# A change to a kernel

A Trainium2 kernel in raw Bass. Each change is traced through the code before it is run; then its result is given, and at the end why.

## The inputs

From the reference program:

~~~python
kernel_name = 'mk_adaln_d2_jaxref_r4_6d753e'
~~~

The reference program's inputs, by name, type and shape:

~~~text
L0_attn_X: float32 [2, 2048, 256]
L0_attn_W_q: float32 [256, 256]
L0_attn_W_k: float32 [256, 256]
L0_attn_W_v: float32 [256, 256]
L0_attn_W_o: float32 [256, 256]
L0_ffn_gate_w: float32 [8, 256]
L0_ffn_expert_w: float32 [8, 256, 256]
L0_c: float32 [2, 256]
L0_wmod: float32 [256, 1536]
L1_attn_key: float32 [512, 4, 256]
L1_attn_value: float32 [512, 4, 256]
L1_attn_u_w: float32 [512, 256]
L1_attn_u_b: float32 [512]
L1_attn_v_w: float32 [512, 256]
L1_attn_v_b: float32 [512]
L1_attn_o_w: float32 [256, 512]
L1_attn_o_b: float32 [256]
L1_attn_pos: float32 [8, 511]
L1_attn_zero: float32 [8, 1]
L1_attn_neg: float32 [8, 511]
L1_ffn_ln_w: float32 [256]
L1_ffn_Wg: float32 [256, 8]
L1_ffn_bg: float32 [8]
L1_ffn_W1a: float32 [8, 256, 1024]
L1_ffn_b1a: float32 [8, 1024]
L1_ffn_W1b: float32 [8, 256, 1024]
L1_ffn_b1b: float32 [8, 1024]
L1_ffn_W2: float32 [8, 1024, 256]
L1_ffn_b2: float32 [8, 256]
L1_c: float32 [2, 256]
L1_wmod: float32 [256, 1536]
~~~

## The kernel

This version passes the check below. Parts that the changes do not touch are left out, as marked.

~~~python
from contextlib import ExitStack
import numpy as np
import concourse.bass as bass
from concourse import mybir
F32 = mybir.dt.float32
BF16 = mybir.dt.bfloat16
I32 = mybir.dt.int32
U32 = mybir.dt.uint32
F32R = mybir.dt.float32r
ACT = mybir.ActivationFunctionType
ALU = mybir.AluOpType
AX = mybir.AxisListType
B, T, D = 2, 2048, 256
NTOK = B * T
P = 128
KT = D // P
CH = 512
TPC = CH // P
NCH = NTOK // CH
CPS = T // CH
NT = NTOK // P
# ... lines 22 to 37 left out
ST = 512
SPT = ST // P
HT = ST // 2
# ... lines 41 to 43 left out
SIZES = [ST, ST, HT, ST, ST, HT, ST, HT] * 3
NTILES = len(SIZES)
# ... lines 46 to 55 stand in the diff
class Count:
    def __init__(self, engine, sem, start=0):
        self.engine, self.sem, self.start, self.n = engine, sem, start, 0
    def add(self, instruction):
        instruction.then_inc(self.sem, 1)
        self.n += 1
    def wait(self):
        self.engine.wait_ge(self.sem, self.start + self.n)
    def step(self, instruction):
        self.add(instruction)
        self.wait()
# ... lines 67 to 70 left out
class Mem:
    of_stage, cleared = [], []
    def __init__(self, nc, stack):
        self.nc, self.stack = nc, stack
    def sb(self, name, shape, dt=F32):
        return self.stack.enter_context(self.nc.sbuf_tensor(name, shape, dt))
    def ps(self, name, shape, dt=F32):
        return self.stack.enter_context(self.nc.psum_tensor(name, shape, dt))
    def sem(self, name):
        taken = self.nc.alloc_semaphore(name)
        Mem.of_stage.append(taken)
        return taken
SA, CA, GA, SB_, CB, GB = range(6)
def guard_gates(nc, mods, own, sign, mag):
    for which in (GA, GB):
# ... lines 86 to 88 left out
        own.step(nc.vector.scalar_tensor_tensor(out=mag, in0=gate, scalar=-1.0, in1=gate,
                                                op0=ALU.mult, op1=ALU.max))
        own.step(nc.vector.tensor_scalar(mag, mag, 0.25, None, ALU.max))
        own.step(nc.vector.scalar_tensor_tensor(out=gate, in0=sign, scalar=-1.0, in1=mag,
                                                op0=ALU.add, op1=ALU.mult))
# ... lines 94 to 102 left out
    own.step(nc.vector.scalar_tensor_tensor(out=spread, in0=spread, scalar=0.25, in1=spread, op0=ALU.mult, op1=ALU.mult))
# ... lines 104 to 111 left out
    own.step(nc.vector.scalar_tensor_tensor(out=k.spread[:, :], in0=k.spread[:, :], scalar=0.25, in1=k.spread[:, :],
                                            op0=ALU.mult, op1=ALU.mult))
# ... lines 114 to 130 left out
def load_scores_rows(engine, k, s, qa, ka, loaded, groups=range(len(Q_PARTS))):
    for g in groups:
        qp, kp = Q_PARTS[g], K_PARTS[g]
        for dst, qk, part in ((qa, 0, qp), (ka, 1, kp)):
# ... lines 135 to 148 left out
        last = nc.tensor.matmul(out[:, hh, 0:width], qa[0:QROWS, hd, q0:q0 + P], ka[0:QROWS, hd, bank * CH:bank * CH + width],
                                start=True, stop=bank < c)
# ... lines 151 to 198 left out
        def rows_of(i):
            return slice(i * TPC, (i + 1) * TPC)
# ... lines 201 to 245 left out
                def add(i, qk):
                    pool.wait_ge(qk_taken, 4 * i + 2 * qk + 2)
                    if not first(i):
                        pool.wait_ge(last_part, 2 * i + qk - 1)
                    nc.gpsimd.tensor_tensor(rem[:, qk, :, :], rot[:, qk, 0, :, :], rot[:, qk, 1, :, :],
                                            ALU.add).then_inc(rot_ready, 1)
# ... lines 252 to 479 left out
def attention(nc, a, k):
    with ExitStack() as stack:
# ... lines 482 to 505 left out
        ones_set, own, recip_ready = m.sem("ones_set"), m.sem("b_own"), m.sem("recip_ready")
# ... lines 507 to 514 stand in the diff
        LOADS = 2 * len(Q_PARTS) + 1
# ... lines 516 to 604 left out
        with nc.Block(no_gpsimd_drain=True) as block:
            @block.gpsimd
            def _(pool):
# ... lines 608 to 612 left out
                def mask(s, n):
                    c, j = units[n]
                    lo = (j - TPC * c) * P
                    for h in range(HG):
                        pool.wait_ge(probs_ready, HG * (UNITS * s + n) + h + 1)
                        block_ = probs[:, (UNITS * s + n) % NPROBS, h, lo:lo + P]
                        last = nc.gpsimd.affine_select(block_, block_, pattern=[[1, P]], compare_op=ALU.is_ge, fill=0.0, base=0,
                                                       channel_multiplier=-1)
# ... lines 621 to 627 stand in the diff
                        if diag_no[n] == 2 * TPC - 1:
                            if s == 0:
                                pool.wait_ge(diag_masked, 2 * TPC)
                                for n1 in range(1, NBUF):
                                    nc.gpsimd.memset(ka[n1][QROWS:QROWS + SPLIT, :, :], 1.0).then_inc(ones_set, 1)
# ... lines 633 to 636 left out
            def _(sp):
                def place(s, buf, c):
                    n = CPS * s + c
                    sp.wait_ge(max_rows_ready, n + 1)
                    for o in range(SPLIT):
# ... lines 642 to 648 stand in the diff
                            clear_slots(at(PER_STAGE * (s - 1) + n // 3, CLEAR, CLEAR))
# ... lines 650 to 659 stand in the diff
            @block.tensor
            def _(pe):
                def maximum(s, buf, u, at_bank):
                    maximum_products(nc, k, qa[buf], ka[buf], u, p_m[:, at_bank, :, :]).then_inc(k.max_scores, 1)
                def scores(s, buf, n, h, more):
                    c, j = units[n]
                    lo = max(0, j - TPC * c) * P
# ... lines 667 to 671 left out
                def values(s, buf, n):
                    c, j = units[n]
                    lo = max(0, j - TPC * c) * P
# ... lines 675 to 856 left out
        gated = m.sb("o_gated", [P, TPC, D])
# ... lines 858 to 860 left out
        x_loaded = [m.sem(f"o_x_loaded{n}") for n in range(2)]
# ... lines 862 to 867 left out
        def rows_of(i):
            return slice(i * TPC, (i + 1) * TPC)
        with nc.Block() as block:
            @block.sync
            def _(sp):
                def load(i):
                    sp.dma_start(xin[:, i % 2, :, :],
                                 a["x"][i * CH:(i + 1) * CH, :].rearrange("(u p) d -> p u d", p=P)).then_inc(x_loaded[i % 2], 16)
                sp.dma_start(w[:, :, :], a["woT"].rearrange("(k p) n -> p k n", p=P)).then_inc(w_loaded, 16)
                load(0)
                load(1)
                sp.dma_start(ew.cT[:, :, :], a["cT1"]).then_inc(c_loaded, 16)
                sp.dma_start(ew.raw_gate[:, :, :], a["gateT"].rearrange("(k p) n -> p k n", p=P)).then_inc(e_loaded, 16)
                sp.dma_start(ew.iota[:, :], a["iota8"]).then_inc(e_loaded, 16)
                sp.dma_start(ew.raw[:, :, :], a["expertT"].rearrange("(k p) n -> p k n", p=P)).then_inc(e_loaded, 16)
                sp.dma_start(ew.wm[:, :, :], a["wmod1"].rearrange("(k p) n -> p k n", p=P)).then_inc(e_loaded, 16)
                clear_last_stage(sp)
                for i in range(2, NCH):
                    sp.wait_ge(x1_ready, i - 1)
                    load(i)
                sp.wait_ge(e_loaded, 16 * E_LOADS)
            @block.gpsimd
            def _(pool):
                pool.wait_ge(e_high, 1)
                nc.gpsimd.tensor_tensor(ew.gate[:, LO, :, :], ew.raw_gate[:, :, :], ew.gate[:, HI, :, :],
                                        ALU.subtract).then_inc(e_ready, 1)
                for bank in range(BANKS):
                    pool.wait_ge(e_high, bank + 2)
                    nc.gpsimd.tensor_tensor(ew.bank(ew.w[:, LO, :, :], bank), ew.bank(ew.raw, bank), ew.bank(ew.w[:, HI, :, :], bank),
                                            ALU.subtract).then_inc(e_ready, 1)
                pool.wait_ge(e_ready, 1 + BANKS)
# ... lines 899 to 949 left out
            def _(dve):
                nc.vector.memset(ew.ones[:, :], 1.0).then_inc(ones_set, 1)
                dve.wait_ge(ones_set, 1)
                dve.wait_ge(c_ready, 1)
                for kt in range(KT):
                    for b in range(B):
                        nc.vector.tensor_scalar(ew.cb[:, kt, b, :], ew.ones[:, :], ew.silu_c[:, kt, b:b + 1], None, ALU.mult
                                                ).then_inc(cb_ready, 1)
                for i in range(NCH):
                    dve.wait_ge(product, i + 1)
                    nc.vector.tensor_tensor(gated[:, :, :], p_o[:, i % 2, :, :], k.mod(0, i // CPS, GA),
                                            ALU.mult).then_inc(scaled, 1)
                    dve.wait_ge(x_loaded[i % 2], 16 * (i // 2 + 1))
                    dve.wait_ge(scaled, i + 1)
                    nc.vector.tensor_tensor(k.x[:, rows_of(i), :], gated[:, :, :], xin[:, i % 2, :, :], ALU.add).then_inc(x1_ready, 1)
                    dve.wait_ge(x1_ready, i + 1)
                    row_stats(nc, k, i)
def top1_experts(nc, a, k, ew):
    EPB = E0 // BANKS
    HALF = E0 // 2
    with ExitStack() as stack:
# ... lines 971 to 985 left out
        paired, half_ready, summed = m.sem("c_paired"), m.sem("c_half_ready"), m.sem("c_summed")
        own = m.sem("c_own")
# ... lines 988 to 998 left out
        with nc.Block() as block:
            @block.sync
            def _(sp):
                clear_last_stage(sp)
# ... lines 1003 to 1097 left out
            def _(dve):
# ... lines 1099 to 1144 left out
                aggregate(nc, Count(dve, own), k).then_inc(k.ve_ready, 1)
# ... lines 1146 to 1151 left out
                dve.wait_ge(mod_copied, len(halves))
# ... lines 1153 to 1159 stand in the diff
        wo = m.sb("w_o1", [P, FB1, D])
# ... lines 1161 to 1166 left out
        token_no = table[:, 2 * NTILES + 3 * E1:2 * NTILES + 3 * E1 + NT]
# ... lines 1168 to 1177 left out
        xn_all, row_ids = xn_rows[:, :, 0:D], xn_rows[:, :, D:SW]
# ... lines 1179 to 1184 left out
        best = m.sb("r_best", [P, 2, CPS, PAIR])
        same, rest = m.sb("r_same", [P, PAIR, E1]), m.sb("r_rest", [P, PAIR, E1])
        first_at, slot = m.sb("r_first_at", [P, PAIR]), m.sb("r_slot", [P, PAIR])
# ... lines 1188 to 1195 stand in the diff
        base = m.sb("r_base", [P, 2, E1])
        lone_from, lone_lin = m.sb("r_lone_from", [P, 1]), m.sb("r_lone_lin", [P, NTILES])
# ... lines 1198 to 1216 left out
        y_built, g_ready, product, taken, x3_ready = (m.sem("d_" + n) for n in ("y_built", "g_ready", "product", "taken", "x3_ready"))
        ve_ready, rstd_ready = m.sem("l_ve_ready"), m.sem("l_rstd_ready")
        n_ready, n_squared, n_ms, n_rms = m.sem("l_n_ready"), m.sem("l_n_squared"), m.sem("l_n_ms"), m.sem("l_n_rms")
# ... lines 1220 to 1226 stand in the diff
        LAST = CPS - 1
# ... lines 1228 to 1235 left out
        def rows_of(j):
            i = (j % B) * CPS + j // B
            return slice(i * TPC, (i + 1) * TPC)
        def row(tile, j, u):
# ... lines 1240 to 1242 left out
        with nc.Block(no_gpsimd_drain=True) as block:
            @block.sync
            def _(sp):
                sp.dma_start(ob_all[:, :], a["o_b"].partition_broadcast(P)).then_inc(small_loaded, 16)
                sp.dma_start(w[:, :, :], a["w_uv"].rearrange("(k p) n -> p k n", p=P)).then_inc(w_loaded, 16)
                sp.dma_start(bias[:, :], a["b_uv"]).then_inc(w_loaded, 16)
                sp.dma_start(toep[:, :, :], a["toep"]).then_inc(w_loaded, 16)
                sp.dma_start(wo[:, :, :], a["o_wT"].rearrange("(f p) n -> p f n", p=P)).then_inc(w_loaded, 16)
                sp.dma_start(ln_all[:, :], a["ln_w"].partition_broadcast(P)).then_inc(small_loaded, 16)
                sp.dma_start(w_l[:, :, :], a["Wg"].rearrange("(k p) n -> p k n", p=P)).then_inc(small_loaded, 16)
                sp.dma_start(b_l[:, :], a["bg"].partition_broadcast(P)).then_inc(small_loaded, 16)
                for dst, src in ((iota, "iota8"), (later, "before"), (ones, "ones"), (table, "tile_table")):
                    sp.dma_start(dst[:, :], a[src]).then_inc(route_loaded, 16)
                clear_last_stage(sp)
# ... lines 1257 to 1262 stand in the diff
                    pool.wait_ge(h_ms, j + 1)
                    nc.gpsimd.tensor_tensor(rms[:, 0, j % 2, :], ms[:, 0, j % 2, :], half[:, :], ALU.pow).then_inc(h_rms, 1)
                def bias_rows(j):
# ... lines 1266 to 1268 left out
                    rows = h[:, j // B % 2, j % B, :, :]
                    nc.gpsimd.tensor_tensor(rows, rows, ob_all[:, :].unsqueeze(1).to_broadcast([P, TPC, D]), ALU.add).then_inc(biased, 1)
                def deviation(j):
                    pool.wait_ge(ve_ready, j + 1)
                    nc.gpsimd.tensor_tensor(k.rstd[:, rows_of(j)], k.ve[:, rows_of(j)], k.neghalf[:, 0:TPC], ALU.pow).then_inc(rstd_ready, 1)
                def inverse_root(j):
                    pool.wait_ge(n_ms, j + 1)
                    nc.gpsimd.tensor_tensor(rms[:, 1, j % 2, :], ms[:, 1, j % 2, :], k.neghalf[:, 0:TPC], ALU.pow).then_inc(n_rms, 1)
                def scatter(g, lo, hi):
                    c, n0, n1 = groups[g]
                    size = (n1 - n0) * TPC
                    for s in range(lo, hi):
# ... lines 1281 to 1283 left out
                        pool.indirect_dma_start(out=k.x_slots[:, :],
                                                out_offset=bass.IndirectOffsetOnAxis(ap=k.slots[:, q, t:t + 1], axis=0),
                                                in_=xn_rows[:, t, :], in_offset=None).then_inc(scattered, 16)
                pool.wait_ge(ve_all, 1)
                nc.gpsimd.tensor_tensor(k.rstd[:, :], k.ve[:, :], k.neghalf[:, :], ALU.pow).then_inc(rstd_all, 1)
# ... lines 1289 to 1324 left out
            def _(act):
# ... lines 1326 to 1409 left out
                square_n(2 * LAST + 1)
# ... lines 1411 to 1418 stand in the diff
                    if which == 1:
                        pe.wait_ge(xn_ready, TPC * (j + 1))
                    else:
                        pe.wait_ge(weighed, j + 1)
# ... lines 1423 to 1508 left out
            def _(dve):
                c_own = Count(dve, own)
                def tt(out, x, y, op):
                    c_own.step(nc.vector.tensor_tensor(out, x, y, op))
                def ts(out, x, s1, s2, op1, op2=None):
                    if op2 is None:
                        c_own.step(nc.vector.tensor_scalar(out, x, s1, None, op1))
                    else:
                        c_own.step(nc.vector.tensor_scalar(out, x, s1, s2, op1, op2))
# ... lines 1518 to 1545 left out
                def weigh(j):
                    if j == 0:
                        dve.wait_ge(small_loaded, 16 * SMALL_LOADS)
                    dve.wait_ge(gn_ready, TPC * (j + 1))
                    rows = xn_all[:, rows_of(j), :]
                    nc.vector.tensor_tensor(rows, rows, ln_all[:, :].unsqueeze(1).to_broadcast([P, TPC, D]),
                                            ALU.mult).then_inc(weighed, 1)
# ... lines 1553 to 1600 left out
                def take_logits(j):
                    dve.wait_ge(logit_psum, j + 1 if j >= 2 * LAST else B * (j // B + 1))
                    nc.vector.tensor_tensor(logits[:, j // B % 2, j % B * TPC:(j % B + 1) * TPC, :], p_logits(j),
                                            b_l[:, :].unsqueeze(1).to_broadcast([P, TPC, E1]), ALU.add).then_inc(logits_taken, 1)
                def choose(g):
                    c, n0, n1 = groups[g]
                    size, lo, hi = (n1 - n0) * TPC, n0 * TPC, n1 * TPC
# ... lines 1608 to 1610 left out
                    dve.wait_ge(logits_taken, B * c + n1)
                    iota_all = iota[:, :].unsqueeze(1).to_broadcast([P, size, E1])
                    for q in range(2):
# ... lines 1614 to 1624 left out
                        if q == 0:
                            c_own.step(nc.vector.scalar_tensor_tensor(out=rest[:, 0:size, :], in0=onehot[:, 0, 0:size, :], scalar=MASKED,
# ... lines 1627 to 1632 stand in the diff
                    tt(cum[:, (g + 1) % 2, :], cum[:, g % 2, :], some[:, :], ALU.add)
                def place(g):
                    c, n0, n1 = groups[g]
# ... lines 1636 to 1640 left out
                    for q in range(2):
                        tt(same[:, 0:size, :], onehot[:, q, 0:size, :], run[:, 0:size, :], ALU.mult)
                        c_own.step(nc.vector.tensor_reduce(out=slot[:, 0:size], in_=same[:, 0:size, :], op=ALU.add, axis=AX.X))
# ... lines 1644 to 1657 stand in the diff
# ... lines 1658 to 1664 left out
                c_own.wait()
# ... lines 1666 to 1708 left out
                weigh(2 * LAST + 1)
# ... lines 1710 to 1719 stand in the diff
                ts(nhalf[:, :], count[:, :], float(HT - 1), None, ALU.add)
# ... lines 1721 to 1755 left out
                tt(owns[:, 0, :, :], owns[:, 0, :, :], owns[:, 1, :, :], ALU.add)
                tt(owns[:, 0, :, :], owns[:, 0, :, :], region_no.unsqueeze(1).to_broadcast([P, NTILES, E1]), ALU.mult)
# ... lines 1758 to 1764 stand in the diff
        NHID = LAG + 1
# ... lines 1766 to 1769 left out
# ... lines 1770 to 1777 stand in the diff
# ... lines 1778 to 1782 left out
        x_loaded = m.sem("f_x_loaded")
# ... lines 1784 to 1788 left out
# ... lines 1789 to 1801 stand in the diff
# ... lines 1802 to 1807 left out
        def last_tile(t):
            return t == NTILES - 1
        with nc.Block(no_gpsimd_drain=True) as block:
            @block.sync
            def _(sp):
# ... lines 1813 to 1831 left out
                def load(t):
# ... lines 1833 to 1839 stand in the diff
# ... lines 1840 to 1853 left out
                    if t >= 2:
                        sp.wait_ge(y_ready, t - 1)
# ... lines 1856 to 1916 left out
            def _(act):
                def round_x(t):
                    act.wait_ge(turned, t + 1)
                    nc.scalar.activation(xT[:, t % 2, HI, :, 0:SIZES[t]], p_t[:, :, 0:SIZES[t]], ACT.Copy).then_inc(xT_high, 1)
                def round_weights(t, q):
# ... lines 1922 to 1929 left out
                    else:
                        if n == 0:
                            act.wait_ge(w2_loaded[par], 16 * (t // 2 + 1))
# ... lines 1933 to 1938 stand in the diff
                for t in range(NTILES):
                    size, par = SIZES[t], t % 2
                    act.wait_ge(b_loaded[par], 16 * 2 * (t // 2 + 1))
                    for f in range(FB):
# ... lines 1943 to 1951 left out
# ... lines 1952 to 1957 stand in the diff
                            round_weights(t + 1, f - AHEAD_AT)
            @block.vector
            def _(dve):
                def rest_of_x(t):
                    size = SIZES[t]
                    dve.wait_ge(xT_high, t + 1)
                    nc.vector.tensor_tensor(xT[:, t % 2, LO, :, 0:size], p_t[:, :, 0:size], xT[:, t % 2, HI, :, 0:size],
                                            ALU.subtract).then_inc(xT_ready, 1)
# ... lines 1966 to 1985 stand in the diff
                                            ALU.subtract).then_inc(w2_ready, 1)
                def hide(t, f):
# ... lines 1988 to 1995 left out
# ... lines 1996 to 2037 stand in the diff
                            pool.wait_ge(w_high, PIECES * t + q + 1)
                            nc.gpsimd.tensor_tensor(piece_part(q, LO), piece_raw(q, t % 2), piece_part(q, HI),
# ... lines 2040 to 2089 stand in the diff
        self.identb = m.sb("identb", [P, P], BF16)
        self.masks = m.sb("masks", [P, P], BF16)
        self.mods = [None, m.sb("mods1", [P, B, 6, D])]
        self.stats = m.sb("stats", [P, NT, 6])
        self.mean, self.ve, self.rstd = m.sb("mean", [P, NT]), m.sb("ve", [P, NT]), m.sb("rstd", [P, NT])
# ... lines 2095 to 2106 stand in the diff
        def dram(name, shape, dt=F32):
# ... lines 2108 to 2114 stand in the diff
        return self.mods[layer][:, at(b, 1, 1), which, :].to_broadcast([P, TPC, D])
    def mod1(self, layer, b, which):
        return self.mods[layer][:, at(b, 1, 1), which, :].rearrange("p o d -> p (o d)")
def end_stage(nc):
    for sem in Mem.cleared:
        nc.release_semaphore(sem)
    Mem.of_stage, Mem.cleared = [], Mem.of_stage
def clear_last_stage(sp):
    for sem in Mem.cleared:
        sp.sem_clear(sem)
def program(nc, a, out):
    Mem.cleared = []
    with ExitStack() as stack:
        m = Mem(nc, stack)
        k = Kept(nc, m)
        Mem.of_stage = []
        with ExitStack() as block0:
# ... lines 2132 to 2141 left out
            with ExitStack() as both:
                ew = ExpertWeights(nc, Mem(nc, both))
                output_projection(nc, a, k, ew)
# ... lines 2145 to 2155 stand in the diff
    a = {"x": g["L0_attn_X"].reshape(NTOK, D)}
# ... lines 2157 to 2178 left out
    for size in SIZES:
        lin.append(2 * whole if size == ST else 2 * WHOLE + lone)
# ... lines 2181 to 2188 stand in the diff
    a["trig"] = np.stack([np.tile(np.cos(angle), (P // DH, 1)), np.tile(sign * np.sin(angle), (P // DH, 1))], axis=1)
# ... lines 2190 to 2192 left out
def kernel(**inputs):
    import concourse.bacc as bacc
    from concourse.bass_utils import run_bass_kernel_spmd
    nc = bacc.Bacc("TRN2", target_bir_lowering=False, num_devices=1)
# ... lines 2197 to 2203 stand in the diff
~~~

## The check

Each version is built for the chip and then run in the instruction-level simulator with its race detector on. The run must end, and the outputs must be finite and agree with the reference within bounds. A version can fail by a data race, a semaphore race, a deadlock, NaN or inf, wrong values, a read of memory that it has not written, or a refusal by the build. The simulator fills memory that was never written with NaN and refuses most reads of bytes that still belong to an earlier tile.

## Change 1, to the kernel above

~~~diff
--- before.py
+++ after.py
@@ -46,10 +46,10 @@
 assert SIZES.count(ST) == WHOLE and SIZES.count(HT) == LONE
 REGION = NTOK + ST
 NSLOT = E1 * REGION + ST
-SW = D + 2
+SW = D + 3
+TOKEN, FIRST, GAP = D, D + 1, D + 2
 CLEAR = TPC * P
-SECOND = NTOK + SPT
-YROWS = SECOND + NTOK + 1
+OUT_ROWS = NTOK + CLEAR
 PAIR = B * TPC
 HI, LO = 0, 1
 PRODUCTS = ((HI, HI), (HI, LO), (LO, HI))
@@ -507,8 +507,8 @@
         IDLE = (NS - 1 + 1) % NBUF
         sign, mag = (qa[IDLE][:, n, 0:2 * B * D].bitcast(F32).rearrange("p (b d) -> p b d", b=B) for n in range(2))
         gates_own = m.sem("b_gates_own")
-        slot_zeros = k.mods[1][:, :, :, :].rearrange("p b s d -> p (b s d)")[:, 0:CLEAR // P * SW]
-        slot_zeros_set, slots_cleared = m.sem("slot_zeros_set"), m.sem("slots_cleared")
+        slot_empty = k.mods[1][:, :, :, :].rearrange("p b s d -> p (b s d)")[:, 0:CLEAR // P * SW]
+        slot_empty_loaded, slots_cleared = m.sem("slot_empty_loaded"), m.sem("slots_cleared")
         CLEARS = NSLOT // CLEAR
         PER_STAGE = CLEARS // (NS - 2)
         assert NSLOT % CLEAR == 0 and CLEARS - PER_STAGE * (NS - 2) == 1 and 3 * PER_STAGE <= UNITS
@@ -621,7 +621,6 @@
                     last.then_inc(diag_masked, 1)
                 for s in range(1, NBUF):
                     load(s)
-                nc.gpsimd.memset(slot_zeros, 0.0).then_inc(slot_zeros_set, 1)
                 for s in range(NS):
                     for n in diag_no:
                         mask(s, n)
@@ -642,7 +641,7 @@
                         sp.dma_start(qa[buf][QROWS + o:QROWS + o + 1, :, c * CH:(c + 1) * CH],
                                      max_rows[o * HG:(o + 1) * HG, c % 2, :]).then_inc(max_placed[c % 2], 16)
                 def clear_slots(rows):
-                    sp.dma_start(k.x_slots[rows, :].rearrange("(p u) d -> p (u d)", p=P), slot_zeros).then_inc(slots_cleared, 16)
+                    sp.dma_start(k.x_slots[rows, :].rearrange("(p u) d -> p (u d)", p=P), slot_empty).then_inc(slots_cleared, 16)
                 def stage(s, buf, more, loads):
                     for n in range(UNITS):
                         if more and not first(s) and n % 3 == 0 and n // 3 < PER_STAGE:
@@ -650,10 +649,11 @@
                         turned = maxima_turned_at(s, n, more)
                         if turned:
                             place(turned[0], (buf + TURN_MAXIMA[n][1]) % NBUF, turned[1])
+                sp.dma_start(slot_empty, a["empty_slots"]).then_inc(slot_empty_loaded, 16)
                 clear_last_stage(sp)
                 for c in range(2):
                     place(0, 0, c)
-                sp.wait_ge(slot_zeros_set, 1)
+                sp.wait_ge(slot_empty_loaded, 16)
                 clear_slots(slice((CLEARS - 1) * CLEAR, CLEARS * CLEAR))
                 all_stages(sp, stage)
                 sp.wait_ge(slots_cleared, 16 * CLEARS)
@@ -1153,7 +1153,7 @@
                 for which in (CA, CB):
                     nc.vector.tensor_scalar(k.mods[1][:, :, which, :], k.mods[1][:, :, which, :], 1.0, None, ALU.add).then_inc(mods_ready, 1)
                 finish(NT - 1, 1)
-def layer1(nc, a, k):
+def layer1(nc, a, k, out):
     with ExitStack() as stack:
         m = Mem(nc, stack)
         w = m.sb("w_uv", [P, KT, 2 * F1])
@@ -1188,8 +1188,6 @@
         onehot, chosen = m.sb("r_onehot", [P, 2, PAIR, E1]), m.sb("r_chosen", [P, 2, PAIR, E1])
         some, cum = m.sb("r_some", [P, E1]), m.sb("r_cum", [P, 2, E1])
         run = m.sb("r_run", [P, PAIR, E1])
-        gap, weight_sum = m.sb("r_gap", [P, CPS, PAIR]), m.sb("r_weight_sum", [P, CPS, PAIR])
-        pair_weights = m.sb("r_pair_weights", [P, 2, CPS, PAIR])
         count_i, half_i = m.sb("r_count_i", [P, E1], I32), m.sb("r_half_i", [P, E1], I32)
         count, nhalf, both = m.sb("r_count", [P, E1]), m.sb("r_nhalf", [P, E1]), m.sb("r_both", [P, 2, E1])
         ends, start = m.sb("r_ends", [P, 2, 2, E1]), m.sb("r_start", [P, 2, E1])
@@ -1220,7 +1218,7 @@
         gn_ready, weighed = m.sem("l_gn_ready"), m.sem("l_weighed")
         logit_psum, logits_taken = m.sem("l_logit_psum"), m.sem("l_logits_taken")
         chosen_ready, counted, ranked, slots_ready = (m.sem("r_" + n) for n in ("chosen_ready", "counted", "ranked", "slots_ready"))
-        total_ready, gap_ready, exp_ready = m.sem("r_total_ready"), m.sem("r_gap_ready"), m.sem("r_exp_ready")
+        total_ready = m.sem("r_total_ready")
         scattered = k.scattered
         W_LOADS, SMALL_LOADS, ROUTE_LOADS = 4, 4, 4
         NB = 2 * B * FB1
@@ -1257,6 +1255,11 @@
                 sp.wait_ge(w_loaded, 16 * W_LOADS)
                 sp.wait_ge(small_loaded, 16 * SMALL_LOADS)
                 sp.wait_ge(route_loaded, 16 * ROUTE_LOADS)
+                for j in range(NCH):
+                    sp.wait_ge(x3_ready, j + 1)
+                    rows = rows_of(j)
+                    sp.dma_start(out[rows.start * P:rows.stop * P, :].rearrange("(u p) d -> p u d", p=P), k.x[:, rows, :]
+                                 ).then_inc(k.x3_stored, 16)
             @block.gpsimd
             def _(pool):
                 def root_mean_square(j):
@@ -1411,8 +1414,6 @@
                 copy(2, 2 * LAST)
                 scale_n(2 * LAST + 1)
                 copy(2, 2 * LAST + 1)
-                act.wait_ge(gap_ready, 1)
-                nc.scalar.activation(pair_weights[:, 1, :, :], gap[:, :, :], ACT.Exp).then_inc(exp_ready, 1)
             @block.tensor
             def _(pe):
                 def turn(which, j):
@@ -1627,6 +1628,9 @@
                                                                       in1=logits[:, c % 2, lo:hi, :], op0=ALU.mult, op1=ALU.add))
                     nc.vector.tensor_tensor(chosen[:, g % 2, 0:size, :], onehot[:, 0, 0:size, :], onehot[:, 1, 0:size, :],
                                             ALU.add).then_inc(chosen_ready, 1)
+                    gaps = row_ids[:, :, GAP - D].rearrange("p (n c u) -> p n c u", n=B, c=CPS)[:, n0:n1, c, :]
+                    best_of = [best[:, q, c, lo:hi].rearrange("p (n u) -> p n u", n=n1 - n0) for q in range(2)]
+                    c_own.add(nc.vector.tensor_tensor(gaps, best_of[1], best_of[0], ALU.subtract))
                     dve.wait_ge(chosen_ready, g + 1)
                     c_own.step(nc.vector.tensor_reduce(out=some[:, :], in_=chosen[:, g % 2, 0:size, :].rearrange("p t e -> p e t"),
                                                        op=ALU.add, axis=AX.X))
@@ -1644,14 +1648,6 @@
                         dst = k.slots[:, q, :].rearrange("p (n c u) -> p n c u", n=B, c=CPS)[:, n0:n1, c, :]
                         nc.vector.tensor_copy(dst, slot[:, 0:size].rearrange("p (n u) -> p n u", n=n1 - n0)).then_inc(slots_ready, 1)
                         dve.wait_ge(slots_ready, 2 * g + q + 1)
-                def token_weights():
-                    ts(weight_sum[:, :, :], pair_weights[:, 1, :, :], 1.0, None, ALU.add)
-                    c_own.step(nc.vector.reciprocal(pair_weights[:, 0, :, :], weight_sum[:, :, :]))
-                    tt(pair_weights[:, 1, :, :], pair_weights[:, 1, :, :], pair_weights[:, 0, :, :], ALU.mult)
-                    for q in range(2):
-                        for n in range(B):
-                            dst = k.weights[:, q, :].rearrange("p (n c u) -> p n c u", n=B, c=CPS)[:, n, :, :]
-                            c_own.add(nc.vector.tensor_copy(dst, pair_weights[:, q, :, n * TPC:(n + 1) * TPC]))
                 aggregate(nc, c_own, k).then_inc(ve_all, 1)
                 c_own.add(nc.vector.memset(cum[:, :, :], 0.0))
                 dve.wait_ge(rstd_all, 1)
@@ -1710,10 +1706,6 @@
                 place(LAST)
                 take_logits(2 * LAST + 1)
                 choose(LAST + 1)
-                c_own.wait()
-                nc.vector.tensor_tensor(gap[:, :, :], best[:, 1, :, :], best[:, 0, :, :], ALU.subtract).then_inc(gap_ready, 1)
-                dve.wait_ge(exp_ready, 1)
-                token_weights()
                 place(LAST + 1)
                 dve.wait_ge(total_ready, 1)
                 c_own.step(nc.vector.tensor_copy(count[:, :], p_total))
@@ -1758,7 +1750,7 @@
                 c_own.step(nc.vector.tensor_reduce(out=used[:, 1, :], in_=owns[:, 0, :, :], op=ALU.add, axis=AX.X))
                 c_own.step(nc.vector.tensor_copy(k.owners[:, :], used[:, 1, :]))
                 ts(k.owner_ids[:, :], used[:, 1, :], 1.0, None, ALU.add)
-def routed_experts(nc, a, k):
+def routed_experts(nc, a, k, out):
     with ExitStack() as stack:
         m = Mem(nc, stack)
         LAG = 2
@@ -1770,8 +1762,11 @@
         b1 = m.sb("f_b1", [P, 2, 2 * FB])
         b2 = m.sb("f_b2", [P, 2, D])
         x = m.sb("f_x", [P, SPT, SW])
-        second, dump = m.sb("f_second", [P, SPT]), m.sb("f_dump", [P, SPT])
-        dump_no = m.sb("f_dump_no", [P, SPT])
+        euler, gap_exp = m.sb("f_euler", [P, SPT]), m.sb("f_gap_exp", [P, SPT])
+        chosen_exp, exp_sum = m.sb("f_chosen_exp", [P, SPT]), m.sb("f_exp_sum", [P, SPT])
+        weight = m.sb("f_weight", [P, SPT])
+        batch_weight = m.sb("f_batch_weight", [P, 2, B, SPT])
+        y_gate = m.sb("f_y_gate", [P, SPT, D])
         y_to = m.sb("f_y_to", [P, 3, SPT], U32)
         xT = m.sb("f_xT", [P, 2, 2, KT, ST], F32R)
         gate = m.sb("f_gate", [P, 2, ST])
@@ -1789,13 +1784,17 @@
         gate_ready, hidden_raw = m.sem("f_gate_ready"), m.sem("f_hidden_raw")
         hidden_high, hidden_ready = m.sem("f_hidden_high"), m.sem("f_hidden_ready")
         y_ready, y_stored = m.sem("f_y_ready"), k.y_stored
-        second_ready, y_to_ready, dump_set = m.sem("f_second_ready"), m.sem("f_y_to_ready"), m.sem("f_dump_set")
+        euler_set, gap_exp_ready, weight_own = m.sem("f_euler_set"), m.sem("f_gap_exp_ready"), m.sem("f_weight_own")
+        y_to_ready, weights_ready, x_free = m.sem("f_y_to_ready"), m.sem("f_weights_ready"), m.sem("f_x_free")
+        half_gated, gate_ready_y, y_biased = m.sem("f_half_gated"), m.sem("f_gate_ready_y"), m.sem("f_y_biased")
         blocks_to = [sum(SIZES[:t]) // P for t in range(NTILES + 1)]
         pieces = [(1, 0), (2, 0), (1, 1), (1, 2), (1, 3), (2, 1)]
         PIECES, AHEAD = len(pieces), 3
         F1P, F2P = 2, FB // 2
         PIECES1, PIECES2 = FB // F1P, FB // F2P
         TURN_AT, AHEAD_AT = 3, FB - AHEAD
+        WEIGHTS_AT, GATE_AT = 4, 4
+        WEIGHT_OWN = 5
         def piece(q, one, two):
             which, n = pieces[q]
             if which == 1:
@@ -1833,7 +1832,7 @@
                     size, par = SIZES[t], t % 2
                     if t:
                         sp.wait_ge(turned, t)
-                        sp.wait_ge(y_to_ready, t)
+                        sp.wait_ge(x_free, t)
                     row = sp.value_load(k.rows[0:1, t:t + 1], min_val=0, max_val=NSLOT - ST)
                     sp.dma_start(x[:, 0:size // P, :], k.x_slots[bass.ds(row, size), :].rearrange("(u p) d -> p u d", p=P)
                                  ).then_inc(x_loaded, 16)
@@ -1933,6 +1932,13 @@
                         if t:
                             act.wait_ge(down_psum, FB * (t - 1) + (n + 1) * F2P)
                     nc.scalar.activation(piece_part(q, HI), piece_raw(q, par), ACT.Copy).then_inc(w_high, 1)
+                def half_gate_of_y(t):
+                    act.wait_ge(x_free, t + 1)
+                    if t:
+                        act.wait_ge(y_ready, t)
+                    for u in range(SIZES[t] // P):
+                        nc.scalar.activation(y_gate[:, u, :], k.mods[1][:, 0, GB, :], ACT.Copy,
+                                             scale=batch_weight[:, t % 2, 0, u:u + 1]).then_inc(half_gated, 1)
                 round_x(0)
                 for q in range(AHEAD):
                     round_weights(0, q)
@@ -1952,6 +1958,8 @@
                         nc.scalar.activation(hidden[:, (n - 1) % NHID, HI, 0:size], gate[:, f % 2, 0:size], ACT.Copy).then_inc(hidden_high, 1)
                         if f == TURN_AT and not last_tile(t):
                             round_x(t + 1)
+                        if f == TURN_AT:
+                            half_gate_of_y(t)
                         if f < PIECES - AHEAD:
                             round_weights(t, AHEAD + f)
                         if f >= AHEAD_AT and not last_tile(t):
@@ -1966,20 +1974,35 @@
                 def find_rows(t):
                     blocks = SIZES[t] // P
                     dve.wait_ge(x_loaded, 16 * t + 16)
-                    nc.vector.tensor_scalar(second[:, 0:blocks], x[:, 0:blocks, D + 1], k.owner_ids[:, t:t + 1], float(SECOND),
-                                            ALU.not_equal, ALU.mult).then_inc(second_ready, 1)
-                    nc.vector.scalar_tensor_tensor(out=dump[:, 0:blocks], in0=x[:, 0:blocks, D], scalar=0.0, in1=dump_no[:, 0:blocks],
-                                                   op0=ALU.is_equal, op1=ALU.mult).then_inc(second_ready, 1)
-                    dve.wait_ge(second_ready, 4 * t + 2)
-                    nc.vector.tensor_tensor(dump[:, 0:blocks], dump[:, 0:blocks], x[:, 0:blocks, D], ALU.add
-                                            ).then_inc(second_ready, 1)
-                    dve.wait_ge(second_ready, 4 * t + 3)
-                    nc.vector.tensor_tensor(second[:, 0:blocks], second[:, 0:blocks], dump[:, 0:blocks], ALU.add
-                                            ).then_inc(second_ready, 1)
-                    dve.wait_ge(second_ready, 4 * t + 4)
                     if t >= 3:
                         dve.wait_ge(y_stored, 16 * blocks_to[t - 2])
-                    nc.vector.tensor_copy(y_to[:, t % 3, 0:blocks], second[:, 0:blocks]).then_inc(y_to_ready, 1)
+                    nc.vector.tensor_copy(y_to[:, t % 3, 0:blocks], x[:, 0:blocks, TOKEN]).then_inc(y_to_ready, 1)
+                def weigh(t):
+                    blocks = SIZES[t] // P
+                    c = Count(dve, weight_own, WEIGHT_OWN * t)
+                    token, chosen_first, owner = x[:, 0:blocks, TOKEN], x[:, 0:blocks, FIRST], k.owner_ids[:, t:t + 1]
+                    exps, chosen, total, w = (b[:, 0:blocks] for b in (gap_exp, chosen_exp, exp_sum, weight))
+                    dve.wait_ge(gap_exp_ready, t + 1)
+                    c.add(nc.vector.scalar_tensor_tensor(out=chosen, in0=chosen_first, scalar=owner, in1=exps,
+                                                         op0=ALU.not_equal, op1=ALU.mult))
+                    c.step(nc.vector.tensor_scalar(total, exps, 1.0, None, ALU.add))
+                    c.add(nc.vector.scalar_tensor_tensor(out=chosen, in0=chosen_first, scalar=owner, in1=chosen,
+                                                         op0=ALU.is_equal, op1=ALU.add))
+                    c.step(nc.vector.reciprocal(total, total))
+                    c.step(nc.vector.tensor_tensor(w, chosen, total, ALU.mult))
+                    for b, side in enumerate((ALU.is_lt, ALU.is_ge)):
+                        last = nc.vector.scalar_tensor_tensor(out=batch_weight[:, t % 2, b, 0:blocks], in0=token, scalar=float(T), in1=w,
+                                                              op0=side, op1=ALU.mult).then_inc(weights_ready if b else x_free, 1)
+                    assert c.n == WEIGHT_OWN
+                def gate_of_y(t):
+                    blocks = SIZES[t] // P
+                    dve.wait_ge(weights_ready, t + 1)
+                    for u in range(blocks):
+                        dve.wait_ge(half_gated, blocks_to[t] + u + 1)
+                        last = nc.vector.scalar_tensor_tensor(out=y_gate[:, u, :], in0=k.mods[1][:, 1, GB, :],
+                                                              scalar=batch_weight[:, t % 2, 1, u:u + 1], in1=y_gate[:, u, :],
+                                                              op0=ALU.mult, op1=ALU.add)
+                    last.then_inc(gate_ready_y, 1)
                 def rest_of_w2(t, q):
                     dve.wait_ge(w_high, PIECES * t + q + 1)
                     nc.vector.tensor_tensor(piece_part(q, LO), piece_raw(q, t % 2), piece_part(q, HI),
@@ -1996,42 +2019,62 @@
                     nc.vector.tensor_tensor(hidden[:, (n - 1) % NHID, LO, 0:size], gate[:, f % 2, 0:size],
                                             hidden[:, (n - 1) % NHID, HI, 0:size],
                                             ALU.subtract).then_inc(hidden_ready, 1)
+                    if f == LAG - 1 and t:
+                        weigh_y(t - 1)
                 def take_y(t):
                     blocks = SIZES[t] // P
                     dve.wait_ge(down_psum, FB * t + FB)
                     if t:
                         dve.wait_ge(y_stored, 16 * blocks_to[t])
                     nc.vector.tensor_tensor(y[:, 0:blocks, :], p_y[:, 0:blocks, :],
-                                            b2[:, t % 2, :].unsqueeze(1).to_broadcast([P, blocks, D]), ALU.add).then_inc(y_ready, 1)
+                                            b2[:, t % 2, :].unsqueeze(1).to_broadcast([P, blocks, D]), ALU.add).then_inc(y_biased, 1)
+                def weigh_y(t):
+                    blocks = SIZES[t] // P
+                    dve.wait_ge(y_biased, t + 1)
+                    dve.wait_ge(gate_ready_y, t + 1)
+                    nc.vector.tensor_tensor(y[:, 0:blocks, :], y[:, 0:blocks, :], y_gate[:, 0:blocks, :], ALU.mult).then_inc(y_ready, 1)
                 rest_of_x(0)
                 dve.wait_ge(w_high, 1)
                 nc.vector.tensor_tensor(piece_part(0, LO), piece_raw(0, 0), piece_part(0, HI), ALU.subtract).then_inc(w1_first_ready, 1)
                 rest_of_w2(0, 1)
-                for u in range(SPT):
-                    last = nc.vector.memset(dump_no[:, u:u + 1], float(-u))
-                last.then_inc(dump_set, 1)
-                dve.wait_ge(dump_set, 1)
                 find_rows(0)
+                weigh(0)
                 for t in range(NTILES):
                     for f in range(FB):
                         hide(t, f)
                         if f == TURN_AT and not last_tile(t):
                             rest_of_x(t + 1)
                             find_rows(t + 1)
+                        if f == GATE_AT:
+                            gate_of_y(t)
+                        if f == WEIGHTS_AT and not last_tile(t):
+                            weigh(t + 1)
                         if f < PIECES - AHEAD and pieces[AHEAD + f][0] == 2:
                             rest_of_w2(t, AHEAD + f)
                         if f >= AHEAD_AT and not last_tile(t) and pieces[f - AHEAD_AT][0] == 2:
                             rest_of_w2(t + 1, f - AHEAD_AT)
                 take_y(NTILES - 1)
+                weigh_y(NTILES - 1)
             @block.gpsimd
             def _(pool):
                 def scatter(t):
                     pool.wait_ge(y_to_ready, t + 1)
                     pool.wait_ge(y_ready, t + 1)
                     for u in range(SIZES[t] // P):
-                        pool.indirect_dma_start(out=k.y_rows[:, :],
+                        pool.indirect_dma_start(out=out[:, :],
                                                 out_offset=bass.IndirectOffsetOnAxis(ap=y_to[:, t % 3, u:u + 1], axis=0),
-                                                in_=y[:, u, :], in_offset=None).then_inc(y_stored, 16)
+                                                in_=y[:, u, :], in_offset=None, compute_op=ALU.add).then_inc(y_stored, 16)
+                def gap_exponential(t):
+                    blocks = SIZES[t] // P
+                    pool.wait_ge(x_loaded, 16 * t + 16)
+                    if t:
+                        pool.wait_ge(weights_ready, t)
+                    nc.gpsimd.tensor_tensor(gap_exp[:, 0:blocks], euler[:, 0:blocks], x[:, 0:blocks, GAP], ALU.pow
+                                            ).then_inc(gap_exp_ready, 1)
+                nc.gpsimd.memset(euler[:, :], float(np.e)).then_inc(euler_set, 1)
+                pool.wait_ge(euler_set, 1)
+                gap_exponential(0)
+                pool.wait_ge(k.x3_stored, 16 * NCH)
                 for t in range(NTILES):
                     for q, (which, n) in enumerate(pieces):
                         if which == 1 and (t, n) != (0, 0):
@@ -2040,50 +2083,10 @@
                                                     ALU.subtract).then_inc(w1_ready, 1)
                     if t:
                         scatter(t - 1)
+                    if not last_tile(t):
+                        gap_exponential(t + 1)
                 scatter(NTILES - 1)
                 pool.wait_ge(y_stored, 16 * blocks_to[NTILES])
-def combine(nc, a, k, out):
-    with ExitStack() as stack:
-        m = Mem(nc, stack)
-        ys = m.sb("g_ys", [P, 2, NT, D])
-        res = m.sb("g_res", [P, NT, D])
-        loaded, stored = [m.sem(f"g_loaded{i}") for i in range(NCH)], m.sem("g_stored")
-        weighed, summed, gated, done = (m.sem("g_" + n) for n in ("weighed", "summed", "gated", "done"))
-        def rows_of(i):
-            return slice(i * TPC, (i + 1) * TPC)
-        with nc.Block() as block:
-            @block.sync
-            def _(sp):
-                for i in range(NCH):
-                    for q in range(2):
-                        row = q * SECOND + 1 + i * CH
-                        sp.dma_start(ys[:, q, rows_of(i), :], k.y_rows[row:row + CH, :].rearrange("(u p) d -> p u d", p=P)
-                                     ).then_inc(loaded[i], 16)
-                clear_last_stage(sp)
-                for i in range(NCH):
-                    sp.wait_ge(done, i + 1)
-                    sp.dma_start(out[i * CH:(i + 1) * CH, :].rearrange("(u p) d -> p u d", p=P), res[:, rows_of(i), :]
-                                 ).then_inc(stored, 16)
-                sp.wait_ge(stored, 16 * NCH)
-            @block.scalar
-            def _(act):
-                for i in range(NCH):
-                    act.wait_ge(loaded[i], 16 * 2)
-                    for t in range(i * TPC, (i + 1) * TPC):
-                        nc.scalar.activation(res[:, t, :], ys[:, 0, t, :], ACT.Copy, scale=k.weights[:, 0, t:t + 1]
-                                             ).then_inc(weighed, 1)
-            @block.vector
-            def _(dve):
-                for i in range(NCH):
-                    rows = res[:, rows_of(i), :]
-                    for t in range(i * TPC, (i + 1) * TPC):
-                        dve.wait_ge(weighed, t + 1)
-                        nc.vector.scalar_tensor_tensor(out=res[:, t, :], in0=ys[:, 1, t, :], scalar=k.weights[:, 1, t:t + 1],
-                                                       in1=res[:, t, :], op0=ALU.mult, op1=ALU.add).then_inc(summed, 1)
-                    dve.wait_ge(summed, (i + 1) * TPC)
-                    nc.vector.tensor_tensor(rows, rows, k.mod(1, i // CPS, GB), ALU.mult).then_inc(gated, 1)
-                    dve.wait_ge(gated, i + 1)
-                    nc.vector.tensor_tensor(rows, rows, k.x[:, rows_of(i), :], ALU.add).then_inc(done, 1)
 class Kept:
     def __init__(self, nc, m):
         self.ident = m.sb("ident", [P, P])
@@ -2095,12 +2098,11 @@
         self.spread, self.neghalf = m.sb("spread", [P, NT]), m.sb("neghalf", [P, NT])
         self.x = m.sb("x", [P, NT, D])
         self.stage0_loaded, self.mods_taken = m.sem("stage0_loaded"), m.sem("mods_taken")
-        self.y_stored, self.scattered = m.sem("y_stored"), m.sem("x_scattered")
+        self.y_stored, self.scattered, self.x3_stored = m.sem("y_stored"), m.sem("x_scattered"), m.sem("x3_stored")
         self.stage_loaded = [m.sem(f"stage_loaded{n}") for n in range(NBUF)]
         self.power_set, self.ve_ready, self.rstd_ready = m.sem("power_set"), m.sem("ve_ready"), m.sem("rstd_ready")
         self.max_scores, self.max_taken = m.sem("max_scores"), m.sem("max_taken")
         self.scaled, self.x2_ready = m.sem("c_scaled"), m.sem("c_x2_ready")
-        self.weights = m.sb("weights", [P, 2, NT])
         self.slots = m.sb("slots", [P, 2, NT], U32)
         self.owners, self.rows = m.sb("owners", [P, NTILES], I32), m.sb("rows", [P, NTILES], I32)
         self.owner_ids = m.sb("owner_ids", [P, NTILES])
@@ -2108,7 +2110,7 @@
             return nc.dram_tensor(name, shape, dt, kind="Internal").ap()
         self.qk_rows = dram("qk_scr", [2 * SPLIT * B * D, T], BF16)
         self.v_scr = dram("v_scr", [NS, P, JT, HG * VW])
-        self.x_slots, self.y_rows = dram("x_slots", [NSLOT, SW]), dram("y_rows", [YROWS, D])
+        self.x_slots = dram("x_slots", [NSLOT, SW])
         self.qk_scr = {(qk, part): self.qk_rows[(qk * SPLIT + part) * B * D:(qk * SPLIT + part + 1) * B * D, :]
                        for qk in range(2) for part in range(SPLIT)}
     def mod(self, layer, b, which):
@@ -2145,11 +2147,9 @@
                 end_stage(nc)
                 top1_experts(nc, a, k, ew)
                 end_stage(nc)
-        layer1(nc, a, k)
+        layer1(nc, a, k, out)
         end_stage(nc)
-        routed_experts(nc, a, k)
-        end_stage(nc)
-        combine(nc, a, k, out)
+        routed_experts(nc, a, k, out)
 def lay_out(inputs):
     g = {n: np.asarray(v) for n, v in inputs.items()}
     swap = np.arange(D) ^ 1
@@ -2181,8 +2181,11 @@
         whole, lone = whole + (size == ST), lone + (size == HT)
     experts = np.arange(E1)
     table = np.concatenate([lin, np.multiply(lin, HT), experts * REGION, experts, experts])
-    token_no = np.arange(P)[:, None] + np.arange(NT) * P + 1
+    token_no = np.arange(P)[:, None] + np.arange(NT) * P
     a["tile_table"] = np.concatenate([np.tile(table, (P, 1)), token_no], axis=1).astype(np.float32)
+    empty = np.zeros((P, TPC, SW), np.float32)
+    empty[:, :, TOKEN] = NTOK + np.arange(CLEAR).reshape(P, TPC)
+    a["empty_slots"] = empty.reshape(P, TPC * SW)
     theta = np.power(np.float32(10000.0), np.float32(-2.0) * np.arange(DH // 2, dtype=np.float32) / np.float32(DH))
     angle = (np.arange(T, dtype=np.float32)[:, None] * theta[None, :]).T.repeat(2, axis=0)
     sign = np.where(np.arange(DH) % 2 == 0, -1, 1).astype(np.float32)[:, None]
@@ -2197,7 +2200,7 @@
     arrays = lay_out(inputs)
     a = {n: nc.dram_tensor(f"in_{n}", v.shape, mybir.dt.from_np(v.dtype), kind="ExternalInput").ap()
          for n, v in arrays.items()}
-    out = nc.dram_tensor("out", [NTOK, D], F32, kind="ExternalOutput").ap()
+    out = nc.dram_tensor("out", [OUT_ROWS, D], F32, kind="ExternalOutput").ap()
     program(nc, a, out)
     r = run_bass_kernel_spmd(nc, [{f"in_{n}": v for n, v in arrays.items()}], core_ids=[0])
-    return r.results[0]["out"].reshape(B, T, D)
+    return r.results[0]["out"][0:NTOK].reshape(B, T, D)
~~~

### Trace

1. The diff, in order.
- Constants: `SW = D + 3`, with columns TOKEN, FIRST and GAP; `OUT_ROWS = NTOK + CLEAR`; SECOND and YROWS go.
- Attention: `slot_zeros` and its memset become `slot_empty`, loaded by DMA from `a["empty_slots"]`, with semaphore `slot_empty_loaded`.
- layer1: takes `out`. The weight buffers, `gap_ready`, `exp_ready`, the ACT exponential and `token_weights` go. sp stores `k.x` to `out` under `k.x3_stored`. `choose` writes the gaps into `row_ids`.
- routed_experts: new buffers euler, gap_exp, chosen_exp, exp_sum, weight, batch_weight and y_gate. sp `load` waits on `x_free` instead of `y_to_ready`. ACT gains `half_gate_of_y`; DVE gains `weigh`, `gate_of_y` and `weigh_y`; Pool gains `gap_exponential` and accumulating scatters into `out`.
- combine, `k.weights` and `y_rows` go. Host: zero-based token numbers, the `empty_slots` table, and `out` sliced to NTOK rows.

2. Attention. Is `slot_empty` filled before it is read? sp issues the load, then `sp.wait_ge(slot_empty_loaded, 16)` precedes the first `clear_slots`. The table is [128, 4*259] and the view is `[:, 0:CLEAR // P * SW]`, 1036 columns of the 3072 in `mods1`. The shapes agree, and the wait closes the read.

3. Empty rows. `empty[:, :, TOKEN] = NTOK + np.arange(CLEAR).reshape(P, TPC)` gives 4096..4607, distinct within each 512-row clear. `out` has 4608 rows, so indices are in bounds. FIRST and GAP are 0, so the exponential is e^0 = 1 and the weight 0.5: finite.

4. layer1 stores. sp waits `x3_ready` j+1, then stores `k.x[:, rows, :]`. Pool in the next stage waits `k.x3_stored` for 16*8 = 128 before any scatter. `x3_stored` belongs to Kept, created before `Mem.of_stage = []`, so it is not cleared between stages. Base rows 0..4095 are in `out` before any add.

5. Gaps. `gaps` is written in `choose(g)` with `c_own.add`; the following `c_own.step` waits on the whole count, and `place` raises `slots_ready` later. The writes of `best` are in left-out lines, so their waits cannot be checked here.

6. `weigh`, counted for t=0: add chosen (1), step total (2, wait 2), add chosen again (3), step reciprocal (4, wait 4), step w (5, wait 5). The assertion of 5 holds; for t=1 the start is 5. The two final operations use w after its wait. For a token whose first choice is the owner, chosen is 0 + 1; otherwise it is exp(gap). Divided by 1+exp(gap), these are the two softmax weights. Values are right.

7. Who reads x, and does `x_free` cover all of them? Readers for tile 0:
- PE transposes, covered by `sp.wait_ge(turned, t)`.
- Pool `gap_exponential(0)`, which raises `gap_exp_ready`; `weigh(0)` waits for it before raising `x_free`.
- DVE `y_to` copy, earlier on the same queue.
- DVE `weigh(0)`: chosen_first twice, waited by the counts; then `in0=token` in both trips of `for b, side in enumerate((ALU.is_lt, ALU.is_ge))`.

The increment is `.then_inc(weights_ready if b else x_free, 1)`. Trip b=0 raises `x_free`; trip b=1 raises `weights_ready`. So `x_free` reaches 1 when the first operation completes, while the second, which also reads `x[:, 0:blocks, TOKEN]`, comes after it.

8. Does another line order load(1) after trip b=1? `load(1)` runs `sp.wait_ge(turned, 1)`, `sp.wait_ge(x_free, 1)`, `value_load`, then `sp.dma_start(x[:, 0:size // P, :], ...)`. `turned` 1 comes from the transposes of tile 0, which depend on x loaded, not on `weights_ready`. The printed waits on `weights_ready` are in `gate_of_y` and in `gap_exponential`, on DVE and Pool. The sp wait `y_ready, t - 1` applies for t>=2 and concerns an earlier tile. The call site of load is partly left out, but nothing printed carries `weights_ready` to sp. The DMA write of x columns 0..258 and the DVE read of column 256 are therefore unordered. The Trainium skill's overview states that engines run in parallel and synchronise only through semaphores, so queue order on DVE does not hold back the DMA. In time the DMA's latency likely exceeds one short DVE operation, yet that orders nothing.

9. Middle trip, t=5: `weigh(6)` runs at f=4 of tile 5. load(7) waits `turned` 7 and `x_free` 7, reached by trip b=0 of `weigh(6)`; trip b=1 of `weigh(6)` remains open. The pattern repeats up to load(23); `weigh(23)` has no later load.

10. Deadlock in the new chain? For tile t, ACT at f=3 waits `x_free` t+1 (from `weigh(t)`, run in the preceding tile) and `y_ready` t (from `weigh_y(t-1)` at f=1). DVE at f=4 waits `half_gated`, then `gap_exp_ready` t+2, which Pool raises after `scatter(t-1)`, needing `y_ready` t. `find_rows(t+1)` waits `y_stored` of tile t-2, scattered by Pool a tile earlier. No cycle appears in the printed lines.

11. Reuse. ACT overwrites `y_gate` after `y_ready` t, its last read. `batch_weight` alternates by t%2, and ACT's reads of t-1 finished before `weigh(t+1)`, since `gate_of_y(t-1)` waited each `half_gated`; DVE's own reads in `gate_of_y(t-1)` are covered by the `gate_ready_y` wait in `weigh_y(t-1)`. `gap_exp` is rewritten after `weights_ready` t. These are closed.

12. Accumulating scatters. The Trainium skill's DMA page says an accumulate must be kept apart from other accesses of the same bytes and needs unique indices. Within a tile the rows are one expert's tokens, distinct, since the two choices differ. Between tiles, `take_y(t)` waits `y_stored` for all earlier blocks before `scatter(t)` can see `y_ready`. That ordering holds.

13. Pad rows. Who writes `out` rows 4096..4607 before the adds? sp stores only 0..4095, and no other line writes them. The first add on each such row reads unwritten output memory. Whether an external output is prefilled is not visible, so this is a possible second fault, met at the first scatter with an empty row, after load(1).

14. Weighing: the x overwrite in step 8 is open for nearly every tile on the printed waits, and arises at the first reload, before any scatter. The pad-row read is later and depends on how outputs are initialised. The forecast is a data race on x between the sp load and the is_ge operation of `weigh`.

Verdict before the run: it fails with a data race (chance of passing: 17 in 100).

### Result

The version failed with a data race.

~~~text
RaceCondition: Single-core race (core 0)
WRITE(f_x) without proper synchronization with prior op READ(f_x) which is DVE instruction #2103, but this WRITE is only synchronized with DVE instructions through #2102. The current op is SDMA packets on HWDGE queue of SP (qSPDynamicHW) engines 0,1,2,3,4,5,6,7,8,9,10,11,12,13,14,15 (#311 on engine 0).
Prior Instruction I-26325 : DVE TensorScalarPtr out=[dt.float32@f_batch_weight_set+4:[[16, 128], [1, 4]]] in=[dt.float32@f_x_set+256:[[1036, 128], [259, 4]], 2048, dt.float32@f_weight_set:[[4, 128], [1, 4]]] op0=AluOpType.is_ge reverse0=False op1=AluOpType.mult reverse1=False apply_transpose=False is_tensor_scalar_addr=False is_scalar_tensor_tensor=True is_tensor_tensor_scan=False negate_second_output=False  update:S[f_weights_ready]++1
Current Instruction I-18616 :  SP DMACopy out=[dt.float32@f_x_set:[[1036, 128], [259, 4], [1, 259]], R64[SP_bcreg0_lo:SP_bcreg0_hi]] in=[dt.float32@x_slots_set:R[SP_tmp_18614][[259, 128], [33152, 4], [1, 259]], R64[SP_bcreg0_lo:SP_bcreg0_hi]] queue=qSPDynamicHW mode=Copy oob_is_err=True cce_op=AluOpType.bypass single_packet=False ant_dge_precooked=True  update:S[f_x_loaded]+=16
~~~

## Trying a fix

Steps 7 to 9 found it: DVE #2103 is the `is_ge` trip of `weigh`, reading `f_x` at column 256 and raising `f_weights_ready`. The SP write of `f_x` is synchronised only through #2102, the `is_lt` trip that raises `x_free`. SP must wait for `weights_ready` before reloading.

~~~diff
--- before.py
+++ after.py
@@ -1833,5 +1833,5 @@
                     if t:
                         sp.wait_ge(turned, t)
-                        sp.wait_ge(x_free, t)
+                        sp.wait_ge(weights_ready, t)
                     row = sp.value_load(k.rows[0:1, t:t + 1], min_val=0, max_val=NSLOT - ST)
                     sp.dma_start(x[:, 0:size // P, :], k.x_slots[bass.ds(row, size), :].rearrange("(u p) d -> p u d", p=P)
~~~

`weights_ready` rises once per tile, on the later trip, so count t covers both reads of TOKEN, the earlier DVE reads and, through `gap_exp_ready`, Pool's read. `x_free` still releases ACT for batch 0. No circular wait appears, since `weights_ready` depends on nothing beyond `x_free` except the next DVE operation. The main risk is step 13: accumulating into pad rows of `out` that no printed line writes, which the race may have hidden. Chance of passing: 66 in 100.

The patched version passed the check.

The pass confirms that counting the `is_ge` trip closes the race, and that the pad-row doubt in the forecast does not fail this check; no chip run was made. The patch cures the fault: `load` now follows the later reader of TOKEN, and `x_free` still releases ACT. It gives up only the overlap of the reload with that last DVE operation. No other printed release of `x` needs mending.

## Why change 1 failed

Engines are ordered only by semaphores (step 8), so the waits before an overwrite must together cover every read of the buffer by another engine. Before the change `load` waited for `y_to_ready`, raised by the last copy in `find_rows`, after the three operations there that read `x` had been waited for.

On a chip the DMA could overwrite TOKEN before `is_ge` reads it, giving a wrong weight. The skill's DMA page puts first-byte latency on the HWDGE path at about 0.6 µs, so the loss is improbable but nothing forbids it (not run).

The trace in hindsight. The forecast was right. Steps 7 and 8 decided it, and both hold: the release on the first trip, then no printed line carrying `weights_ready` to SP.

Step 8 rested partly on the left-out call site of `load`, and step 5 on the left-out writes of `best`. Step 13's doubt, the pad rows 4096 to 4607 of `out`, concerns lines that the patched version keeps, and that version passed. Whether a chip prefills these rows is not shown, but the host returns only `[0:NTOK]`, so their values do not reach the result.

To carry over. When a loop puts a buffer-release semaphore on one trip and another semaphore on a later trip, list every instruction that reads the buffer and check that the waits before the overwrite together cover each of them, on every engine.
